# A change to a kernel

A Trainium2 kernel in raw Bass. Each change is traced through the code before it is run; then its result is given, and at the end why.

## The inputs

The reference program's inputs, by name, type and shape:

~~~text
L0_attn_u: float32 [4, 1024, 256]
L0_attn_Wq: float32 [256, 256]
L0_attn_bq: float32 [256]
L0_attn_Wk: float32 [256, 256]
L0_attn_bk: float32 [256]
L0_attn_Wv: float32 [256, 256]
L0_attn_bv: float32 [256]
L0_attn_ssm_k_kernel: float32 [256, 512]
L0_attn_ssm_k_D: float32 [256]
L0_attn_ssm_kernel: float32 [32, 512]
L0_attn_D: float32 [32]
L0_attn_Wo: float32 [256, 256]
L0_attn_bo: float32 [256]
L0_ffn_Wr: float32 [256, 8]
L0_ffn_W1: float32 [8, 256, 1024]
L0_ffn_W2: float32 [8, 1024, 256]
L0_c: float32 [4, 256]
L0_wmod: float32 [256, 1536]
~~~

## The kernel

This version passes the check below. Parts that the changes do not touch are left out, as marked.

~~~python
from contextlib import ExitStack, contextmanager
import numpy as np
import concourse.bass as bass
from concourse import mybir
ALU = mybir.AluOpType
ACT = mybir.ActivationFunctionType
AX = mybir.AxisListType
F32 = mybir.dt.float32
I32 = mybir.dt.int32
U32 = mybir.dt.uint32
F32R = mybir.dt.float32r
P = 128
B, L, D = 4, 1024, 256
TB = L // P
TILES = B * TB
# ... lines 16 to 31 left out
E, F, TOPK = 8, 1024, 2
TOKENS = B * L
CAP = -(-TOKENS * TOPK * 5 // (4 * E))
SLOTS = E * CAP
FC = F // P
BLOCKS = CAP // P
NB = (4, 3, 3)
GROUPS = len(NB)
# ... lines 40 to 45 left out
OUT_ROWS = TOKENS + CAP
LISTS = E * BLOCKS
REST = LISTS - BLOCKS
HALF_ROWS = TOKENS // 2
MAGIC = 12582912.0
FIRST, PAIR, LAST = range(GROUPS), range(GROUPS, 3 * GROUPS), range(GROUPS, 2 * GROUPS)
# ... lines 52 to 58 left out
BITS = 30
# ... lines 60 to 65 left out
def constants():
# ... lines 67 to 73 left out
    token = (np.arange(B)[None, None, :] * L + np.arange(TB)[None, :, None] * P + p[:, None, None]).reshape(P, TILES)
    code = np.where(token < HALF_ROWS, token - HALF_ROWS, token - HALF_ROWS + 1)
    trash = TOKENS + (np.arange(LISTS)[None, :] % BLOCKS) * P + p[:, None] - HALF_ROWS
    table = np.concatenate([np.tile(np.arange(1, P + 1), (P, 1)), np.tile(np.arange(LISTS), (P, 1)), code, trash], axis=1)
    return {
        "dft": forward,
        "idft": np.ascontiguousarray(forward.T),
        "ident": np.eye(P, dtype=np.float32),
        "sign": np.stack([1.0 - 2.0 * (p % 2), 2.0 * (p % 2) - 1.0], 1).astype(np.float32),
        "group_ones": same.astype(np.float32),
        "group_before": (same & (p[:, None] < p[None, :])).astype(np.float32),
        "digit_int": np.tile(np.append(4 ** np.arange(BITS // 2 - 1, -1, -1)[:, None] * np.arange(1, 4), [0, 0, 0]).astype(np.int32), (P, 1)),
        "expert_id": np.tile(np.arange(E, dtype=np.float32), (P, 1)),
        "slot_base": ((p // 16) * CAP).astype(np.float32)[:, None],
# ... lines 88 to 92 left out
    def link(self, instruction):
        self.n += 1
        instruction.then_inc(self.sem, 1)
        self.eng.wait_ge(self.sem, self.base + self.n)
# ... lines 97 to 104 left out
def adaln_block(nc, u, w_qkv, b_all, k_taps, kD, ssm, sD, w_out, Wr, W1, W2, cT, wmod, K, out):
    with ExitStack() as ctx:
        def sb(name, shape, dt=F32):
            return ctx.enter_context(nc.sbuf_tensor(name, shape, dt))
        def sem(name):
            return ctx.enter_context(nc.semaphore(name))
        qkv = sb("qkv", [P, TILES, WIDE])
        qkv_at = nc.sbuf_base - 4 * TILES * WIDE
        arena = sb("arena", [P, ARENA])
        arena_at = nc.sbuf_base - 4 * ARENA
        qkv_r = nc.alloc_sbuf_tensor_at("qkv_rounded", [P, TILES, WIDE], F32R, offset=qkv_at)
        arena_r = nc.alloc_sbuf_tensor_at("arena_rounded", [P, ARENA], F32R, offset=arena_at)
        ps = ctx.enter_context(nc.psum_tensor("ps", [P, 8, BANK], F32))
        def parts(name, start, shape):
            size = int(np.prod(shape[1:]))
            return parts_at(name, (start, start + size), shape)
        def parts_at(name, starts, shape):
            return [nc.alloc_sbuf_tensor_at(f"{name}_{part}", shape, F32R, offset=arena_at + 4 * start)
                    for start, part in zip(starts, ("high", "low"))]
        def region(start, size):
            return arena[:, start:start + size]
        R1, R2, FT, IT, KK0, WO0, WQ0, MA0, BI0, T0 = (
# ... lines 127 to 129 left out
        kk_parity = region(T0 + 1024, 2048)
        wmod_a = region(T0 + 1024, DC * 2 * D).rearrange("p (c n) -> p c n", c=DC)
        wmod_b = region(IT, DC * 4 * D).rearrange("p (c n) -> p c n", c=DC)
        ssm_pad = region(T0 + 3072, PAD)
# ... lines 134 to 137 left out
        h_full = [region(T0 + BANK * i, BANK) for i in range(2)]
# ... lines 139 to 146 left out
        kk_real, kk_imag = (region(start, 1024).rearrange("p (j e) -> p j e", j=JR) for start in (KK0 + 2304, T0 + 3072))
        parity_spec = [region(start, 2048).rearrange("p (j h e) -> p j h e", j=JT, h=2) for start in (T0 + 1024, R2, FT + 2048)]
        spec = region(R1, 2048).rearrange("p (j h e) -> p j h e", j=JT, h=2)
        folded = [[region(start + 1024 * parity, 1024).rearrange("p (j h e) -> p j h e", j=JP, h=2) for parity in range(2)]
                  for start in (T0 + 1024, IT + 2048, KK0)]
        folded_1 = [region(start, 1024).rearrange("p (j h e) -> p j h e", j=JP, h=2) for start in (T0, MA0 + PAD)]
        tmp = [region(R1 + 2048 + 1024 * i, 1024).rearrange("p (j h e) -> p j h e", j=JR, h=2) for i in range(2)]
        k_stage = region(R2 + 2048, 2048).rearrange("p (c e) -> p c e", c=TB)
        kv_buf = [region(R1 + 2048 * i, 2048).rearrange("p (t j i) -> p t j i", t=TILES, i=NJ) for i in range(2)]
# ... lines 156 to 158 left out
        qy = [region(T0 + 512 * g, 512).rearrange("p (t j i) -> p t j i", t=2 * B, i=NJ) for g in range(4)]
# ... lines 160 to 164 left out
        bo_gated = region(T0 + 3072, B * D).rearrange("p (b n) -> p b n", b=B)
        group_ones_r = arena_r[:, KK0 + 3968:KK0 + 3968 + P]
        routing = region(MA0, 2048).rearrange("p (a t e) -> p a t e", a=8, t=TILES)
        logits, _, top_v, top_f, first, second, routed, slot_t = (routing[:, a] for a in range(8))
        both = routing[:, 4:6]
        probs = qkv[:, :, 3 * D:WIDE]
        gate_l = region(T0, 256)
        is_gt = region(T0 + 256, 256)
        is_eq = region(T0 + 512, 256)
        scan = region(T0 + 768, 256)
        rank = region(T0 + 1024, 256)
        keep = region(T0 + 1280, 256)
        ones_l = region(T0 + 1536, 256)
        junk = [region(T0 + start, 256) for start in (1792, 3072, 3328)]
        picked = region(T0 + 2048, 256).rearrange("p (t e) -> p t e", t=TILES)
        top_i = region(T0 + 2304, 256).bitcast(U32).rearrange("p (t e) -> p t e", t=TILES)
        gate_cols = region(T0 + 2816, 256).rearrange("p (r e b q) -> p r e b q", r=2, e=E, b=B)
# ... lines 182 to 193 stand in the diff
        code_of = [arena_r[:, start:start + TILES * REST].rearrange("p (t n) -> p t n", n=REST)
                   for start in (KK0 + TILES * BLOCKS, IT)]
        w_raw = [qkv[:, 16 * i:16 * i + 16, 0:D] for i in range(2)]
        w1_parts = [parts(f"w1_{i}", start, [P, DC * F]) for i, start in enumerate((R1, IT))]
        w2_parts = [arena_r[:, FT:FT + 4096].rearrange("p (a f d) -> p a f d", a=2, d=D),
                    qkv_r[:, 0:16, 2 * D:3 * D].rearrange("p (a f) d -> p a f d", a=2)]
        hid_parts = parts("hidden", KK0, [P, FC * BANK])
        xeT_parts = [[arena_r[:, R2 + 1024 * (2 * a + dc) + 256:R2 + 1024 * (2 * a + dc) + 768] for dc in range(DC)]
                     for a in range(2)]
        y_sb = [region(R2 + 1024 * i, D) for i in range(RING)]
        gate_rows, x_rows, prob_rows = (qkv[:, 16:16 + BLOCKS, lo:hi] for lo, hi in ((D, 2 * D), (2 * D, 3 * D), (3 * D, WIDE)))
        turned_marks = [region(R2 + 768 + 1024 * i, P) for i in range(2)]
        ident = sb("ident_sb", [P, P])
        group_ones = sb("group_ones_sb", [P, P])
        group_before = sb("group_before_sb", [P, P])
        sign = sb("sign_sb", [P, 2])
        eps = sb("eps", [P, 1])
        unread = sb("unread", [P, 1])
        c_sb = sb("c_sb", [P, DC, B])
        c_exp = sb("c_exp", [P, DC, B])
        siluT = sb("siluT", [P, DC, B])
        modT = sb("modT", [P, 4, DC, B])
        stats = sb("stats", [P, TB, 6])
        mean_var = sb("mean_var", [P, TB, 2])
        std = sb("std", [P, TB])
        shift = sb("shift", [P, TB])
        wr_sb = sb("wr_sb", [P, DC, E])
        sD_sb = sb("sD_sb", [HEADS, 1])
        digit_int = sb("digit_int_sb", [P, 3 * BITS // 2 + 3], I32)
        reached = sb("reached", [P, 3])
        expert_id = sb("expert_id_sb", [P, E])
        slot_base = sb("slot_base_sb", [P, 1])
        theta = sb("theta", [P, 1], I32)
        base = sb("base", [P, 3], I32)
# ... lines 228 to 236 stand in the diff
        chain_v, chain_g = sem("vector_chain"), sem("gpsimd_chain")
        idle_set, x_half_in, var_half, std_half, shift_half, h_half, wmod_late_in = (
            sem(n) for n in ("idle_set", "x_half_in", "var_half", "std_half", "shift_half", "h_half", "wmod_late_in"))
        consts_in, c_in, w_qkv_in, kk_in, kD_in, ssm_in, wmod_in, bias_in, dft_in, idft_in = (
            sem(n) for n in ("consts_in", "c_in", "w_qkv_in", "kk_in", "kD_in", "ssm_in", "wmod_in",
                             "bias_in", "dft_in", "idft_in"))
        eps_set, exp_c, siluT_ready, modT_psum, modT_ready, mod_psum, mod_read, mod_ready, mod_out = (
            sem(n) for n in ("eps_set", "exp_c", "siluT_ready", "modT_psum", "modT_ready", "mod_psum", "mod_read",
                             "mod_ready", "mod_out"))
        ident_in, wo_in = sem("ident_in"), sem("wo_in")
        kkT_ready, kk_spec_psum, ssm_ready, ssm_out = (
            sem(n) for n in ("kkT_ready",
                             "kk_spec_psum", "ssm_ready", "ssm_out"))
# ... lines 250 to 272 left out
        centred, exp_done, gate_ready, gateT_psum, count_ready, count_psum, slots_ready, slotT_psum = (
            sem(n) for n in ("centred", "exp_done", "gate_ready", "gateT_psum", "count_ready",
                             "count_psum", "slots_ready", "slotT_psum"))
        w_high, w_low, xeT_high, xeT_low, hid_high, hid_low = (
            sem(n) for n in ("w_high", "w_low", "xeT_high", "xeT_low", "hid_high", "hid_low"))
        waited, table_in, gates_out, rows_out, x2_out = (
            sem(n) for n in ("waited", "table_in", "gates_out", "rows_out", "x2_out"))
        mark_psum, mark_copied = sem("mark_psum"), sem("mark_copied")
        lanes_ready, codes_ready, code_psum, rest_copied, from_ready, to_ready = (
            sem(n) for n in ("lanes_ready", "codes_ready", "code_psum", "rest_copied", "from_ready", "to_ready"))
# ... lines 283 to 289 left out
        def rows_of(b, lo, hi):
            return tile_view[:, :, bass.ds(b, 1), lo:hi].rearrange("p t o n -> p t (o n)")
        def mod_of(table, b, m, shape):
            return table[:, bass.ds(b, 1), m, :].to_broadcast(shape)
# ... lines 294 to 297 left out
        def backwards(v):
            last = v[:, v.shape[1] - 1:v.shape[1]]
            return bass.AP(last.tensor, last.offset, [last.ap[0], [-1, v.shape[1]]])
# ... lines 301 to 311 left out
        def join_parities(dst, src):
            even, odd = (parity_tiles(src, o) for o in range(2))
            nc.vector.tensor_tensor(dst[:, 0:JR // 2], even, odd, ALU.add)
            return nc.vector.tensor_tensor(dst[:, JR // 2:JR], even, odd, ALU.subtract)
# ... lines 316 to 321 left out
        def turned_half(link):
            nc.vector.scalar_tensor_tensor(s_re[:, :, 1], s_im[:, :, 0], sign[:, 1:2], s_re[:, :, 1], ALU.mult, ALU.add)
            link(nc.vector.scalar_tensor_tensor(s_im[:, :, 1], s_re[:, :, 0], sign[:, 0:1], s_im[:, :, 1], ALU.mult, ALU.add))
        def taps_of(unit):
            return (part[:, :, columns(unit)].unsqueeze(2).to_broadcast([P, JR, 2, COLS]) for part in (kk_real, kk_imag))
        def real_products(link, unit):
            k_re, k_im = taps_of(unit)
            nc.vector.tensor_tensor(t0, k_re, s_re, ALU.mult)
            link(nc.vector.tensor_tensor(t1, k_im, s_im, ALU.mult))
        def real_difference(link):
            link(nc.vector.tensor_tensor(t0, t0, t1, ALU.subtract))
        def imaginary_products(link, unit):
            k_re, k_im = taps_of(unit)
            nc.vector.tensor_tensor(t1, k_re, s_im, ALU.mult)
            link(nc.vector.tensor_tensor(s_re, k_im, s_re, ALU.mult))
        def imaginary_sum(link):
            link(nc.vector.tensor_tensor(s_im, t1, s_re, ALU.add))
        def folded_product(dve, link, unit):
            if unit >= 3:
                dve.wait_ge(conv_psum, CT * (unit - 2))
            for parity, op in enumerate((ALU.add, ALU.subtract)):
# ... lines 343 to 354 left out
        def at(pair, k):
            e, g = pair * 2 + k // GROUPS, k % GROUPS
            return e, g, pair * 2 * GROUPS + k, pair * 2 * BLOCKS + k // GROUPS * BLOCKS + FIRST_BLOCK[g], k // GROUPS * BLOCKS + FIRST_BLOCK[g]
        block = ctx.enter_context(nc.Block())
        @block.sync
        def _(sp):
# ... lines 361 to 365 left out
            sp.dma_start(ident[:], K["ident"]).then_inc(ident_in, 16)
            sp.dma_start(wqkvT, w_qkv.rearrange("(c p) n -> p c n", p=P)).then_inc(w_qkv_in, 16)
            sp.dma_start(x_buf[1], u_tiles[1]).then_inc(x_in[1], 16)
            sp.dma_start(bias, b_all.to_broadcast([P, 4 * D])).then_inc(bias_in, 16)
# ... lines 370 to 375 left out
            for dst, name in ((sign, "sign"), (group_ones, "group_ones"),
                              (group_before, "group_before"), (digit_int, "digit_int"),
                              (expert_id, "expert_id"),
                              (slot_base, "slot_base")):
                sp.dma_start(dst[:], K[name]).then_inc(consts_in, 16)
# ... lines 381 to 406 left out
            for h in range(HEADS):
# ... lines 408 to 410 left out
                if h == 1:
                    sp.dma_start(woT, w_out.rearrange("(c p) n -> p c n", p=P)).then_inc(wo_in, 16)
                    for b in range(B):
                        sp.dma_start(mod_d[:, b].rearrange("p m d -> p (m d)"),
                                     mod_dram[b:b + 1, :].to_broadcast([P, 4 * D])).then_inc(mod_d_in, 16)
                if h == 3:
                    sp.wait_ge(mod_d_in, 16 * B)
                if 4 <= h < 4 + B:
                    sp.dma_start(row_tiles[h - 4, :, :, 0:D],
                                 mod_d[:, h - 4, 3:4, :].to_broadcast(ALL)).then_inc(gates_out, 16)
# ... lines 421 to 437 left out
            for b in range(B):
                if b == 0:
                    sp.wait_ge(attn_psum, B)
                    sp.dma_start(table, K["table"]).then_inc(table_in, 16)
# ... lines 442 to 450 left out
        def _(pool):
# ... lines 452 to 457 left out
            nc.gpsimd.tensor_tensor(ssm_pad[0:HEADS, TOEP - 1:TOEP], ssm_pad[0:HEADS, TOEP - 1:TOEP], sD_sb[:],
                                    ALU.add).then_inc(ssm_ready, 2)
            pool.wait_ge(w_qkv_high, 1)
            nc.gpsimd.tensor_tensor(wqkv_parts[0][1][:], wqkvT[:, 0], wqkv_parts[0][0][:].bitcast(F32),
                                    ALU.subtract).then_inc(w_qkv_low, 1)
            for b in range(B):
                for g in range(4):
                    high, low = (hT_parts[b % 2][a][:, g % 2, g // 2 * BANK:(g // 2 + 1) * BANK] for a in range(2))
                    pool.wait_ge(hT_high, 4 * b + g + 1)
                    nc.gpsimd.tensor_tensor(low, h_full[g % 2], high.bitcast(F32), ALU.subtract).then_inc(hT_low, 1)
                    if b == 0 and g == 1:
                        pool.wait_ge(kk_in, 16)
                        pool.wait_ge(kD_in, 16)
                        nc.gpsimd.tensor_tensor(kkT[0:1, 0, :], kkT[0:1, 0, :], kD_row[0:1, :], ALU.add).then_inc(kkT_ready, 1)
            with pool.Fori(0, HEADS // 2) as hh:
                for s in range(2):
                    h = hh * 2 + s
                    pool.wait_ge(toep_high, h + 1)
                    nc.gpsimd.tensor_tensor(toep_parts[s][1][:], backwards(toep_raw[s]), toep_parts[s][0][:].bitcast(F32),
                                            ALU.subtract).then_inc(toep_low, 1)
                    for g in range(4):
                        pool.wait_ge(kv_high, 4 * h + g + 1)
                        quarter = slice(512 * g, 512 * g + 512)
                        nc.gpsimd.tensor_tensor(kv_parts[s][1][:, quarter], kv_flat[s][:, quarter],
                                                kv_parts[s][0][:, quarter].bitcast(F32), ALU.subtract).then_inc(kv_low, 1)
            def weights_low(e, pieces):
                q = e % 2
                for piece in pieces:
                    pool.wait_ge(w_high, PIECES * e + piece + 1)
                    nc.gpsimd.tensor_tensor(w_piece(q, 1, piece), raw_piece(q, piece), w_piece(q, 0, piece).bitcast(F32),
                                            ALU.subtract).then_inc(w_low, 1)
            def gather(e, g):
                for j in range(FIRST_BLOCK[g], FIRST_BLOCK[g] + NB[g]):
                    column = e * BLOCKS + j
# ... lines 492 to 494 left out
            def add_rows(e, g):
                for j in range(FIRST_BLOCK[g], FIRST_BLOCK[g] + NB[g]):
                    column = e * BLOCKS + j
# ... lines 498 to 501 left out
                    nc.gpsimd.indirect_dma_start(
                        out[:, :], bass.IndirectOffsetOnAxis(ap=to_row[:, column:column + 1], axis=0),
                        y_sb[column % RING], None, compute_op=ALU.add).then_inc(added[column % RING], 16)
# ... lines 505 to 521 left out
            for i in range(RING):
                pool.wait_ge(added[i], 16 * len(range(i, LISTS, RING)))
        @block.scalar
        def _(act):
            def copy(dst, src):
                return nc.scalar.activation(dst, src, ACT.Copy)
# ... lines 528 to 630 left out
            copy(group_ones_r, group_ones[:]).then_inc(ones_ready, 1)
# ... lines 632 to 652 left out
            for k, width in enumerate((BLOCKS, REST)):
# ... lines 654 to 659 left out
            def groups(pair, ks):
                for k in ks:
# ... lines 662 to 667 left out
                    if ks is not LAST or g < GROUPS - 1:
                        turned(n + 1)
                    if ks is not LAST:
                        kk = k // GROUPS + 1
                        pieces = (PIECES_OF_FIRST if ks is FIRST else PIECES_OF)[g]
# ... lines 673 to 675 left out
                    for t in range(NB[g]):
                        i = (local + t) % RING
                        act.wait_ge(ye_psum, kb + t + 1)
                        if ks is not FIRST or local + t >= RING:
                            act.wait_ge(added[i], (pair * (2 * BLOCKS // RING) + (local + t) // RING) * 16)
# ... lines 681 to 683 left out
            groups(0, FIRST)
# ... lines 685 to 688 left out
        def _(dve):
            chain = Chain(dve, chain_v)
            link = chain.link
            def tt(o, a, b_, op):
                return nc.vector.tensor_tensor(o, a, b_, op)
# ... lines 694 to 700 left out
            def finish_stats(b):
# ... lines 702 to 710 left out
                nc.vector.scalar_tensor_tensor(shift[:, first:TB], mean_var[:, first:TB, 0], -1.0, std[:, first:TB],
                                               ALU.mult, ALU.mult).then_inc(x_shift_ready, 1)
                dve.wait_ge(x_shift_ready, b + 1)
            def first_half_stats():
# ... lines 715 to 724 left out
                nc.vector.scalar_tensor_tensor(shift[:, 0:TB // 2], mean_var[:, 0:TB // 2, 0], -1.0, std[:, 0:TB // 2],
                                               ALU.mult, ALU.mult).then_inc(shift_half, 1)
                dve.wait_ge(shift_half, 1)
            def h_rows(b, pieces=range(4)):
                for g in pieces:
# ... lines 730 to 733 left out
                    nc.vector.tensor_scalar(h_full[g % 2], ps[:, g], modT[:, 2, dc, b:b + 1], modT[:, 0, dc, b:b + 1],
                                            ALU.mult, ALU.add).then_inc(h_full_ready, 1)
            def clamp(m):
                v = mod_row[0:B, m * D:(m + 1) * D]
                link(nc.vector.tensor_scalar(clamp_b[0:B, :], v, -1.0, None, ALU.mult))
                nc.vector.tensor_scalar(clamp_a[0:B, :], v, 0.0, 2.0, ALU.is_ge, ALU.mult)
                link(tt(clamp_b[0:B, :], clamp_b[0:B, :], v, ALU.max))
                nc.vector.tensor_scalar_max(clamp_b[0:B, :], clamp_b[0:B, :], 0.25)
                link(nc.vector.tensor_scalar_add(clamp_a[0:B, :], clamp_a[0:B, :], -1.0))
                link(tt(v, clamp_a[0:B, :], clamp_b[0:B, :], ALU.mult))
# ... lines 744 to 752 left out
            def taps_joined():
# ... lines 754 to 756 left out
                for dst, part in ((kk_real, real), (kk_imag, imag)):
                    last = join_parities(dst.unsqueeze(2), kk_parity_view[:, part])
                link(last)
                dve.sem_inc(taps_ready, 1)
            def qkv_rows(b, t):
                dve.wait_ge(qkv_psum, TB * b + t + 1)
                bank = 4 + 2 * (t % 2)
                tt(qkv[:, t * B + b, 0:3 * D], ps[:, bank:bank + 2].rearrange("p a n -> p (a n)")[:, 0:3 * D], bias[:, 0:3 * D],
                   ALU.add).then_inc(qkv_ready, 1)
# ... lines 766 to 805 left out
            tt(siluT[:], c_sb[:], c_exp[:], ALU.mult).then_inc(siluT_ready, 1)
# ... lines 807 to 817 left out
            tt(wqkv_parts[1][1][:], wqkvT[:, 1], wqkv_parts[1][0][:].bitcast(F32), ALU.subtract).then_inc(w_qkv_low, 1)
# ... lines 819 to 863 left out
            def first_products(h, b):
                k_i = tile_view[:, :, b, h * NJ + 2 * D:(h + 1) * NJ + 2 * D].unsqueeze(2).to_broadcast([P, TB, NJ, NJ])
                v_j = tile_view[:, :, b, h * NJ + D:(h + 1) * NJ + D].unsqueeze(3).to_broadcast([P, TB, NJ, NJ])
                return tt(kv_buf[h][:, b::B], k_i, v_j, ALU.mult)
            def products(h, s):
                for g in range(4):
                    tiles = slice(8 * g, 8 * g + 8)
                    k_i = qkv[:, tiles, bass.ds(h * NJ + 2 * D, NJ)].unsqueeze(2).to_broadcast([P, 8, NJ, NJ])
                    v_j = qkv[:, tiles, bass.ds(h * NJ + D, NJ)].unsqueeze(3).to_broadcast([P, 8, NJ, NJ])
                    tt(kv_buf[s][:, tiles], k_i, v_j, ALU.mult).then_inc(kv_ready, 1)
            def gate_and_sum(h, s):
                for g in range(4):
                    tiles = slice(8 * g, 8 * g + 8)
                    q_i = qkv[:, tiles, bass.ds(h * NJ, NJ)].unsqueeze(2).to_broadcast([P, 8, NJ, NJ])
                    dve.wait_ge(mix_psum, 4 * h + g + 6)
                    tt(qy[g], ps[:, 4 * s + g].rearrange("p (t j i) -> p t j i", t=8, i=NJ), q_i,
                       ALU.mult).then_inc(mix_read, 1)
                    dve.wait_ge(mix_read, 4 * h + g + 1 + 8)
                    dve.sem_inc(waited, 1)
                    nc.vector.tensor_reduce(qkv[:, tiles, bass.ds(h * NJ, NJ)],
                                            qy[g], AX.X, ALU.add).then_inc(head_summed, 1)
# ... lines 885 to 899 left out
            tt(bo_gated, bias[:, 3 * D:4 * D].unsqueeze(1).to_broadcast([P, B, D]), mod_d[:, :, 0, :], ALU.mult).then_inc(bo_ready, 1)
            gate_and_sum(HEADS - 2, 0)
            for b in range(B):
                tt(wo_gated[:, b], woT, mod_d[:, b, 0:1, :].to_broadcast([P, DC, D]), ALU.mult).then_inc(wo_ready, 1)
            gate_and_sum(HEADS - 1, 1)
            def add_bias(b):
                dve.wait_ge(bo_ready, 1)
                dve.wait_ge(x_again_in[b % 2], 16 * (b // 2 + 1))
                tt(x_again[b % 2], x_again[b % 2], bo_gated[:, b:b + 1, :].to_broadcast(ALL), ALU.add).then_inc(x_ready, 1)
            def residual(b):
# ... lines 910 to 912 left out
                tt(rows_of(b, D, 2 * D), att, x_again[b % 2], ALU.add).then_inc(x2_ready, 1)
# ... lines 914 to 925 left out
                nc.vector.scalar_tensor_tensor(shift[:], mean_var[:, :, 0], -1.0, std[:], ALU.mult, ALU.mult).then_inc(shift_ready, 1)
                dve.wait_ge(shift_ready, b + 1)
            def of_row(v, b):
                return v.rearrange("p (t b) e -> p t b e", b=B)[:, :, b] if len(v.shape) == 3 else v.rearrange("p (t b) -> p t b", b=B)[:, :, b]
            ROUTES = [P, TB, E]
            def centre_logits(b):
# ... lines 932 to 936 left out
                tt(row, row, greatest.unsqueeze(2).to_broadcast(ROUTES), ALU.subtract).then_inc(centred, 1)
            def choose_experts(b):
                prob, total, lower = of_row(probs, b), of_row(row_sum, b), of_row(row_max, b)
                dve.wait_ge(exp_done, b + 1)
                link(nc.vector.tensor_reduce(total, prob, AX.X, ALU.add))
                link(nc.vector.reciprocal(total, total))
                link(tt(prob, prob, total.unsqueeze(2).to_broadcast(ROUTES), ALU.mult))
                for t in range(b, TILES, B):
                    last = nc.vector.max(top_v[:, t, :], probs[:, t, :])
                link(last)
                for t in range(b, TILES, B):
# ... lines 948 to 951 left out
                ids = expert_id[:].unsqueeze(1).to_broadcast(ROUTES)
                for which, op in ((lower, ALU.min), (total, ALU.max)):
                    last = tt(which, index[:, :, 0], index[:, :, 1], op)
                link(last)
                for which, mask in ((lower, first), (total, second)):
                    last = tt(of_row(mask, b), ids, which.unsqueeze(2).to_broadcast(ROUTES), ALU.is_equal)
                link(last)
                gate, mark = of_row(picked, b), of_row(routed, b)
                link(tt(mark, of_row(first, b), of_row(second, b), ALU.add))
                link(tt(gate, prob, mark, ALU.mult))
                link(nc.vector.tensor_scalar_add(mark, mark, -1.0))
                for r in range(2):
                    last = tt(gate_cols[:, r, :, b].rearrange("p e q -> p q e"), gate[:, r::2], mark[:, r::2], ALU.add)
                last.then_inc(gate_ready, 1)
            add_bias(0)
            add_bias(1)
            residual(0)
            residual(1)
            for b in range(B):
                if b == B - 1:
                    choose_experts(b - 1)
                if b + 2 < B:
                    add_bias(b + 2)
                centre_logits(b)
                if b + 2 < B:
                    residual(b + 2)
                    choose_experts(b)
            choose_experts(B - 1)
# ... lines 980 to 985 stand in the diff
            link(nc.vector.tensor_copy(gate_l, ps[:, 0, 0:256]))
            with chain.loop(BITS // 2 // ROUNDS, 4 * ROUNDS) as turn:
                for i in range(ROUNDS):
                    n = turn * ROUNDS + i
                    link(tt(cand[:], base[:], accepted[:].to_broadcast([P, 3]), ALU.bitwise_or))
                    for d in range(3):
                        last = nc.vector.tensor_scalar(junk[d], gate_l, cand[:, d:d + 1].bitcast(F32), None, ALU.is_ge, ALU.add,
                                                       accum_out=count[:, d:d + 1])
                    last.then_inc(count_ready, 1)
                    link(tt(theta[:], theta[:], accepted[:], ALU.bitwise_or))
                    tt(base[:], theta[:].to_broadcast([P, 3]), digit_int[:, bass.ds(n * 3 + 3, 3)], ALU.bitwise_or)
                    dve.wait_ge(count_psum, n + 1)
                    link(nc.vector.scalar_tensor_tensor(reached[:], ps[:, 1, 0:3], float(CAP), cand[:].bitcast(F32),
                                                        ALU.is_ge, ALU.mult))
# ... lines 1000 to 1022 stand in the diff
                src = ps[:, 2, par * P:(par + 1) * P].rearrange("p (e b q) -> p q b e", e=E, b=B)
                last = nc.vector.tensor_copy(dst, src)
            link(last)
            link(tt(chosen, slot_t.unsqueeze(1).to_broadcast([P, 2, TILES, E]), both, ALU.mult))
# ... lines 1027 to 1049 stand in the diff
                nc.vector.tensor_scalar(late, v, 0.0, -1.0, ALU.is_gt, ALU.mult)
                link(nc.vector.scalar_tensor_tensor(none, v, 0.0, trash[:, lo:hi], ALU.is_equal, ALU.mult))
                nc.vector.scalar_tensor_tensor(from_row[:, lo:hi], v, float(HALF_ROWS), late, ALU.add, ALU.add).then_inc(from_ready, 1)
                link(tt(none, none, late, ALU.add))
                nc.vector.scalar_tensor_tensor(to_row[:, lo:hi], v, float(HALF_ROWS), none, ALU.add, ALU.add).then_inc(to_ready, 1)
            def weights_low(pieces):
# ... lines 1056 to 1068 stand in the diff
            dve.wait_ge(code_psum, 2)
            nc.vector.tensor_copy(code_rest[:, 0:REST], ps[:, 5, 2 * P:2 * P + REST]).then_inc(rest_copied, 1)
            def turned(n):
                for dc in range(DC):
# ... lines 1073 to 1079 stand in the diff
                link(tt(code_rest[:, 0:REST], code_rest[:, 0:REST], ps[:, 3, 0:REST], ALU.add))
                row_numbers(code_rest[:, 0:REST], BLOCKS, LISTS)
            def groups(pair, ks):
                for k in ks:
                    e, g, n, kb, local = at(pair, k)
                    width = NB[g] * P
                    for f in range(FC):
                        dve.wait_ge(hid_high, FC * n + f + 1)
                        nc.vector.scalar_tensor_tensor(hid_parts[1][:, BANK * f:BANK * f + width], ps[:, f % 4, 0:width], 0.0,
                                                       hid_parts[0][:, BANK * f:BANK * f + width].bitcast(F32),
                                                       ALU.max, ALU.subtract).then_inc(hid_low, 1)
                    if ks is not LAST or g < GROUPS - 1:
                        turned(n + 1)
                    if ks is FIRST and g == 0:
                        second_choices()
                    for t in range(NB[g]):
                        i, block = (local + t) % RING, FIRST_BLOCK[g] + t
                        dve.wait_ge(ye_part, kb + t + 1)
                        nc.vector.scalar_tensor_tensor(y_sb[i], ps[:, 4 + (local + t) % 2, 0:D], prob_rows[:, block, bass.ds(e, 1)],
                                                       y_sb[i], ALU.mult, ALU.add).then_inc(ye_sum, 1)
                        dve.wait_ge(ye_sum, kb + t + 1)
                        tt(y_sb[i], y_sb[i], gate_rows[:, block], ALU.mult).then_inc(ye_ready, 1)
                    if ks is FIRST and g == 0:
                        rest_of_rows()
            turned(0)
            groups(0, FIRST)
# ... lines 1106 to 1109 left out
        def _(pe):
            mm, transpose = nc.tensor.matmul, nc.tensor.transpose
            pe.wait_ge(idle_set, 1)
            for _ in range(5):
                mm(ps[:, 7, :], idle[:, 0:P], idle, start=True, stop=True)
            pe.wait_ge(siluT_ready, 1)
            pe.wait_ge(wmod_in, 16)
            def modulation_columns(i, w, lo):
                for dc in range(DC):
                    for c in range(DC):
                        last = mm(modT_ps[:, i, dc], w[:, c, lo + dc * P:lo + (dc + 1) * P], siluT[:, c, :],
# ... lines 1121 to 1124 left out
            def late_modulation():
# ... lines 1126 to 1129 left out
                for a in range(2):
                    for c in range(DC):
                        last = mm(ps[0:B, 1 + a, :], siluT[:, c, :], wmod_b[:, c, a * BANK:(a + 1) * BANK],
                                  start=c == 0, stop=c == DC - 1)
                    last.then_inc(mod_psum, 1)
            def taps_spectrum():
# ... lines 1136 to 1138 left out
                for j in range(JP):
                    for parity in range(2):
                        for c in range(parity, CT, 2):
                            last = mm(ps[:, j, parity * D:(parity + 1) * D], dft[:, c, j * P:(j + 1) * P], kkT[:, c, :],
# ... lines 1143 to 1145 left out
            def h_transposes(b, pieces=range(4)):
# ... lines 1147 to 1154 left out
                for g in pieces:
# ... lines 1156 to 1158 left out
                    for t in range(4):
                        last = transpose(ps[:, g, t * P:(t + 1) * P],
                                         x_buf[b % 2][:, half * 4 + t, dc * P:(dc + 1) * P], ident[:])
                    last.then_inc(hT_psum, 1)
            def qkv_products(b, tiles):
                pe.wait_ge(hT_low, 4 * b + 2 * (tiles[0] // (TB // 2)) + 2)
                for tb in tiles:
# ... lines 1166 to 1170 left out
                    for lo, hi, times in ((0, 512, in_order), (512, 768, every_other)):
                        for dc in range(DC):
                            for i, (a, x) in enumerate(PASSES):
                                last = mm(ps[:, bank + lo // BANK, 0:hi - lo], hT_parts[b % 2][a][:, dc, times],
                                          wqkv_parts[dc][x][:, lo:hi], start=dc == 0 and i == 0, stop=dc == DC - 1 and i == 2)
# ... lines 1176 to 1179 left out
            for _ in range(FILL_FIRST):
                mm(ps[:, 7, :], idle[:, 0:P], idle, start=True, stop=True)
            pe.wait_ge(w_qkv_low, 2)
            def forward(unit):
# ... lines 1184 to 1186 left out
                for j in range(JP):
                    pe.wait_ge(spec_ready, JP * unit + j + 1)
                    for parity in range(2):
                        for c in range(parity, CT, 2):
                            e = slice(2 * D + columns(unit).start, 2 * D + columns(unit).stop)
                            halves = tile_view[:, c::CT, b, e]
                            last = mm(ps[:, j, parity * D:(parity + 1) * D].rearrange("p (h e) -> p h e", h=2),
                                      dft[:, c, j * P:(j + 1) * P], halves, start=c == parity, stop=c == CT - 2 + parity)
                    last.then_inc(spec_psum, 1)
            def inverse(unit):
                pe.wait_ge(qkv_ready, TB * B)
                for i, c in enumerate(BY_PARITY):
# ... lines 1199 to 1201 left out
                    for j in range(JP):
                        last = mm(ps[:, 4 + c, 0:D].rearrange("p (h e) -> p h e", h=2), idft[:, j, c * P:(c + 1) * P],
# ... lines 1204 to 1235 left out
            for _ in range(FILL_HEADS):
                mm(ps[:, 0, 0:P], group_ones[:], ident[:], start=True, stop=True)
            with pe.Fori(0, HEADS // 2) as hh:
                for s in range(2):
                    h = hh * 2 + s
                    pe.wait_ge(toep_low, h + 1)
                    for g in range(4):
# ... lines 1243 to 1245 left out
                        for o in range(OFFS):
                            lo = max(2 * g, o)
                            if lo <= 2 * g + 1:
                                steps.append((o, lo))
                        for n, (o, lo) in enumerate(steps):
                            cnt = (2 * g + 2 - lo) * B
                            src = slice((lo - o) * B * 64, (lo - o) * B * 64 + cnt * 64)
                            for i, (a, x) in enumerate(PASSES):
                                last = mm(ps[:, 4 * s + g, (lo - 2 * g) * B * 64:BANK],
# ... lines 1255 to 1257 left out
            def y_transposes(b):
                for g in range(4):
# ... lines 1260 to 1264 left out
                    for t in range(4):
                        tb = (g % 2) * 4 + t
                        last = transpose(ps[:, g % 2, t * P:(t + 1) * P],
                                         tile_view[:, tb, b, (g // 2) * P:(g // 2 + 1) * P], ident[:])
                    last.then_inc(yT_psum, 1)
            def attention_out(b):
# ... lines 1271 to 1276 left out
                for tb in range(TB):
                    for cc in range(DC):
                        last = mm(ps[:, 4 + tb // 2, (tb % 2) * D:(tb % 2 + 1) * D], yT[:, cc, tb * P:(tb + 1) * P],
                                  wo_gated[:, b, cc, :], start=cc == 0, stop=cc == DC - 1)
                last.then_inc(attn_psum, 1)
            def h2_transposes(b):
                if 1 <= b < B - 1:
                    pe.wait_ge(logit_ready, b)
                for g in range(4):
# ... lines 1286 to 1290 left out
                    for t in range(4):
                        last = transpose(ps[:, 2 + g % 2, t * P:(t + 1) * P],
                                         tile_view[:, half * 4 + t, b, 2 * D + dc * P:2 * D + (dc + 1) * P], ident[:])
                    last.then_inc(h2T_psum, 1)
            def router(b):
                for tb in range(TB):
                    if tb % 4 == 0:
                        pe.wait_ge(h2T_ready, 4 * b + tb // 2 + 2)
                    for cc in range(DC):
                        last = mm(ps[:, LOGIT_BANK[b], tb * E:(tb + 1) * E], h2T[b][:, cc, tb * P:(tb + 1) * P], wr_sb[:, cc, :],
# ... lines 1301 to 1313 left out
            for par in range(2):
                cols = gate_cols[:, par].rearrange("p e b q -> p (e b q)")
                last = transpose(ps[:, 0, par * P:(par + 1) * P], cols, ident[:])
            last.then_inc(gateT_psum, 1)
            def rows_back(n):
                b, m = n // 4, n % 4
                if n >= 2:
                    pe.wait_ge(h2_ready, n - 1)
                for t in range(2):
                    for dc in range(DC):
                        last = transpose(ps[:, 6 + m % 2, t * D + dc * P:t * D + (dc + 1) * P],
                                         h2T[b][:, dc, (2 * m + t) * P:(2 * m + t + 1) * P], ident[:])
                last.then_inc(h2_psum, 1)
            rows_back(0)
            pe.wait_ge(ones_ready, 1)
            for i in range(BITS // 2):
                pe.wait_ge(count_ready, i + 1)
# ... lines 1331 to 1340 stand in the diff
            last.then_inc(slotT_psum, 1)
            def mark_rows(bank, codes, lanes, width, by_chunk):
                for t in range(TILES):
                    if by_chunk and t % 8 == 0:
                        pe.wait_ge(lanes_ready, t // 8 + 1)
                    end = mm(ps[:, bank, 0:width], lanes(t), codes[:, t], start=t == 0, stop=t == TILES - 1)
                end.then_inc(code_psum, 1)
            def mark_rows_turned(k, bank, codes, width, by_chunk):
                for t in range(TILES):
                    if by_chunk and t % 8 == 0:
                        pe.wait_ge(lanes_ready, t // 8 + 1)
                    end = mm(ps[0:width, bank, 0:P], codes[:, t], lane_first[:, t], start=t == 0, stop=t == TILES - 1)
                end.then_inc(mark_psum, 1)
                pe.wait_ge(mark_copied, k + 1)
                transpose(ps[:, bank, 2 * P:2 * P + width], turned_marks[k][0:width, :], ident[0:width, 0:width]).then_inc(code_psum, 1)
            def of_second(t):
                return lane_second[:, t // 2, t % 2]
            pe.wait_ge(codes_ready, 1)
            mark_rows_turned(0, 4, code_0, BLOCKS, True)
            pe.wait_ge(codes_ready, 2)
            mark_rows_turned(1, 5, code_of[0], REST, False)
            def transpose_rows(e, g):
                pe.wait_ge(xe_in[g], 16 * NB[g] * (e + 1))
                for dc in range(DC):
                    for t in range(NB[g]):
                        last = transpose(ps[:, 6 + dc, t * P:(t + 1) * P],
                                         x_rows[:, FIRST_BLOCK[g] + t, dc * P:(dc + 1) * P], ident[:])
                last.then_inc(xeT_psum, 1)
            def groups(pair, ks):
                for k in ks:
                    e, g, n, kb, local = at(pair, k)
                    q, width = k // GROUPS % 2, NB[g] * P
                    if g == 0:
                        pe.wait_ge(w_low, PIECES * (e + 1) - (PIECES // 2 if ks is FIRST else 0))
                    pe.wait_ge(xeT_low, DC * (n + 1))
# ... lines 1376 to 1381 stand in the diff
                            for i, (a, x) in enumerate(PASSES):
                                last = mm(ps[:, f % 4, 0:width], w1_parts[q][a][:, dc * F + f * P:dc * F + (f + 1) * P],
                                          xeT_parts[x][dc][:, 0:width],
                                          start=dc == 0 and i == 0, stop=dc == DC - 1 and i == 2)
                        last.then_inc(hid_psum, 1)
                    if ks is not LAST or g < GROUPS - 1:
                        transpose_rows(e + (g + 1) // GROUPS, (g + 1) % GROUPS)
                    if ks is FIRST and g == 0:
                        pe.wait_ge(w_low, PIECES)
                    for t in range(NB[g]):
                        bank = 4 + (local + t) % 2
                        if ks is not FIRST or local + t >= 2:
                            pe.wait_ge(ye_sum, kb + t - 1)
                        for f in range(FC):
# ... lines 1396 to 1398 left out
                            mm(ps[:, bank].rearrange("p (a d) -> p a d", a=2), high, w2_parts[q][:, :, f], start=f == 0, stop=False)
                            last = mm(ps[:, bank, 0:D], low, w2_parts[q][:, 0, f], start=False, stop=f == FC - 1)
                        last.then_inc(ye_psum, 1)
                    if ks is FIRST and g == 0:
                        pe.wait_ge(lanes_ready, 8)
                        pe.wait_ge(codes_ready, 3)
                        mark_rows(3, code_of[1], of_second, REST, False)
            transpose_rows(0, 0)
            groups(0, FIRST)
# ... lines 1408 to 1410 left out
def kernel(**inputs):
# ... lines 1412 to 1433 left out
    for name, a in laid_out.items():
        a = np.ascontiguousarray(a)
        arrays[f"in_{name}"] = a
        args.append(nc.dram_tensor(f"in_{name}", a.shape, mybir.dt.from_np(a.dtype), kind="ExternalInput").ap())
    for name, a in constants().items():
        arrays[f"const_{name}"] = a
        tables[name] = nc.dram_tensor(f"const_{name}", a.shape, mybir.dt.from_np(a.dtype), kind="ExternalInput").ap()
# ... lines 1441 to 1444 left out
~~~

## The check

Each version is built for the chip and then run in the instruction-level simulator with its race detector on. The run must end, and the outputs must be finite and agree with the reference within bounds. A version can fail by a data race, a semaphore race, a deadlock, NaN or inf, wrong values, a read of memory that it has not written, or a refusal by the build. The simulator fills memory that was never written with NaN and refuses most reads of bytes that still belong to an earlier tile. The race detector takes semaphore waits and drains, with what follows from them, as order. Queue order serves between TensorE's matmuls and transposes, except in the row-tile case below; on another engine it does not order a compute instruction's write after an earlier compute instruction's read, whatever the distance. It also counts as data races, when nothing orders them, two engines on one PSUM bank and 32-partition quadrant, reads included; two matmuls from different row tiles of one tiling mode into one bank and quadrant; and two Pool instructions in which different Q7 cores both read or both write the same 16 partitions, the cores being counted from each operand's start partition. A wait on an engine's compute instruction covers its earlier compute instructions. Most reads of SBUF or PSUM bytes last written under another tensor's name are refused, padding included.

## Change 1, to the kernel above

~~~diff
--- before.py
+++ after.py
@@ -182,12 +182,14 @@
         row_max, row_sum = (region(T0 + 2560 + TILES * i, TILES) for i in range(2))
         chosen = region(T0 + 2048, 512).rearrange("p (r t e) -> p r t e", r=2, t=TILES)
         slot = region(T0 + 2656, 64).rearrange("p (r t) -> p r t", r=2)
-        slot_hi, slot_lo = (region(T0 + 1280 + 64 * i, 64).rearrange("p (r t) -> p r t", r=2) for i in range(2))
+        slot_hi = region(T0 + 1280, 64).rearrange("p (r t) -> p r t", r=2)
         code_rest, after_half, unused = (region(T0 + start, LISTS) for start in (1408, 1536, 1616))
         table = region(T0 + 3584, P + 2 * LISTS + TILES)
         lane, block_id, code, trash = (table[:, lo:hi] for lo, hi in (
             (0, P), (P, P + LISTS), (P + LISTS, P + LISTS + TILES), (P + LISTS + TILES, P + 2 * LISTS + TILES)))
         from_row, to_row = (region(T0 + 3904 + LISTS * i, LISTS).bitcast(U32) for i in range(2))
+        slot_hi_ps, slot_lo_ps = (ps[:, 3, 64 * i:64 * i + 64].rearrange("p (r t) -> p r t", r=2) for i in range(2))
+        code_ps = ps[:, 3, 128:128 + TILES]
         lane_first = arena_r[:, IT:IT + 4096].rearrange("p (t n) -> p t n", n=P)
         lane_second = qkv_r[:, 16:32, 0:D].rearrange("p t (o n) -> p t o n", n=P)
         code_0 = arena_r[:, KK0:KK0 + TILES * BLOCKS].rearrange("p (t n) -> p t n", n=BLOCKS)
@@ -228,9 +230,7 @@
         cand = sb("cand", [P, 3], I32)
         accepted = sb("accepted", [P, 1], I32)
         count = sb("count", [P, 4], F32R)
-        need = sb("need", [P, 1])
-        row_total = sb("row_total", [P, 1])
-        before = sb("before", [P, 1])
+        last_slot = sb("last_slot", [P, 1])
         mod_dram = nc.dram_tensor("mod_scratch", [B, 4 * D], F32)
         ssm_dram = nc.dram_tensor("ssm_scratch", [HEADS, PAD], F32)
         row_dram = nc.dram_tensor("row_scratch", [TOKENS, ROW], F32)
@@ -980,6 +980,7 @@
             nc.vector.tensor_copy(count[:, 3:4], eps[:])
             nc.vector.memset(theta[:], 0)
             nc.vector.memset(ones_l, 1.0)
+            nc.vector.tensor_scalar_add(last_slot[:], slot_base[:], float(CAP))
             nc.vector.memset(accepted[:], 0)
             nc.vector.tensor_copy(base[:], digit_int[:, 0:3])
             dve.wait_ge(gateT_psum, 1)
@@ -1000,23 +1001,18 @@
                     link(nc.vector.tensor_reduce(accepted[:].bitcast(F32), reached[:], AX.X, ALU.max))
             link(tt(theta[:], theta[:], accepted[:], ALU.bitwise_or))
             th = theta[:].bitcast(F32)
-            nc.vector.tensor_scalar(is_gt, gate_l, th, None, ALU.is_gt, ALU.add,
-                                    accum_out=count[:, 0:1]).then_inc(count_ready, 1)
-            link(nc.vector.tensor_scalar(is_eq, gate_l, th, None, ALU.is_equal, ALU.add, accum_out=row_total[:]))
+            nc.vector.tensor_scalar(is_gt, gate_l, th, None, ALU.is_gt, ALU.add, accum_out=count[:, 0:1])
+            nc.vector.tensor_scalar(is_eq, gate_l, th, None, ALU.is_equal, ALU.add,
+                                    accum_out=count[:, 1:2]).then_inc(count_ready, 1)
+            dve.wait_ge(count_ready, BITS // 2 + 1)
+            nc.vector.tensor_tensor_scan(scan, ones_l, is_gt, 0.0, ALU.mult, ALU.add)
+            link(nc.vector.tensor_tensor_scan(keep, ones_l, is_eq, 0.0, ALU.mult, ALU.add))
             dve.wait_ge(count_psum, BITS // 2 + 1)
-            link(nc.vector.tensor_scalar(need[:], ps[:, 1, 0:1], -1.0, float(CAP), ALU.mult, ALU.add))
-            nc.vector.tensor_tensor_scan(scan, ones_l, is_eq, 0.0, ALU.mult, ALU.add).then_inc(count_ready, 1)
-            dve.wait_ge(count_ready, BITS // 2 + 2)
-            dve.wait_ge(count_psum, BITS // 2 + 2)
-            link(nc.vector.tensor_copy(before[:], ps[:, 1, 0:1]))
-            link(nc.vector.scalar_tensor_tensor(rank, scan, before[:], is_eq, ALU.add, ALU.subtract))
-            link(nc.vector.scalar_tensor_tensor(rank, rank, need[:], is_eq, ALU.is_lt, ALU.mult))
-            link(tt(keep, is_gt, rank, ALU.add))
-            link(nc.vector.tensor_tensor_scan(scan, ones_l, keep, 0.0, ALU.mult, ALU.add))
-            nc.vector.tensor_copy(row_total[:], scan[:, 255:256]).then_inc(count_ready, 1)
-            dve.wait_ge(count_psum, BITS // 2 + 3)
-            link(nc.vector.tensor_scalar(before[:], ps[:, 1, 0:1], slot_base[:], None, ALU.add))
-            nc.vector.scalar_tensor_tensor(rank, scan, before[:], keep, ALU.add, ALU.mult).then_inc(slots_ready, 1)
+            nc.vector.scalar_tensor_tensor(scan, scan, ps[:, 1, 4:5], is_gt, ALU.add, ALU.mult)
+            link(nc.vector.scalar_tensor_tensor(keep, keep, ps[:, 1, 5:6], is_eq, ALU.add, ALU.mult))
+            link(tt(scan, scan, keep, ALU.add))
+            nc.vector.scalar_tensor_tensor(rank, scan, last_slot[:], scan, ALU.is_le, ALU.mult).then_inc(slots_ready, 1)
+            dve.wait_ge(table_in, 16)
             dve.wait_ge(slotT_psum, 1)
             for par in range(2):
                 dst = slot_t.rearrange("p (q r b) e -> p q r b e", r=2, b=B)[:, :, par]
@@ -1027,23 +1023,24 @@
             link(nc.vector.tensor_reduce(slot, chosen, AX.X, ALU.add))
             link(nc.vector.tensor_scalar(slot_hi, slot, 1.0 / P, -(P + 1) / 2 / P, ALU.mult, ALU.add))
             link(nc.vector.tensor_scalar_add(slot_hi, slot_hi, MAGIC))
+            nc.vector.tensor_scalar_add(slot_hi_ps, slot_hi, -MAGIC)
             link(nc.vector.tensor_scalar_add(slot_hi, slot_hi, -MAGIC))
-            link(nc.vector.scalar_tensor_tensor(slot_lo, slot_hi, -float(P), slot, ALU.mult, ALU.add))
-            dve.wait_ge(table_in, 16)
-            def mark_codes(dst, r, lo, hi):
+            nc.vector.tensor_copy(code_ps, code)
+            link(nc.vector.scalar_tensor_tensor(slot_lo_ps, slot_hi, -float(P), slot, ALU.mult, ALU.add))
+            def mark_codes(dst, slots, numbers, lo, hi):
                 shape = [P, TILES, hi - lo]
-                link(tt(dst, block_id[:, lo:hi].unsqueeze(1).to_broadcast(shape), slot_hi[:, r].unsqueeze(2).to_broadcast(shape),
+                link(tt(dst, block_id[:, lo:hi].unsqueeze(1).to_broadcast(shape), slots.unsqueeze(2).to_broadcast(shape),
                         ALU.is_equal))
-                tt(dst, dst.bitcast(F32), code.unsqueeze(2).to_broadcast(shape), ALU.mult).then_inc(codes_ready, 1)
+                tt(dst, dst.bitcast(F32), numbers.unsqueeze(2).to_broadcast(shape), ALU.mult).then_inc(codes_ready, 1)
             def mark_lanes(r, c):
                 if r:
                     dst, shape = lane_second[:, 4 * c:4 * c + 4], [P, 4, 2, P]
                     lanes = lane.unsqueeze(1).unsqueeze(1).to_broadcast(shape)
-                    slots = slot_lo[:, 1, 8 * c:8 * c + 8].rearrange("p (t o) -> p t o", o=2).unsqueeze(3).to_broadcast(shape)
+                    slots = slot_lo_ps[:, 1, 8 * c:8 * c + 8].rearrange("p (t o) -> p t o", o=2).unsqueeze(3).to_broadcast(shape)
                 else:
                     dst, shape = lane_first[:, 8 * c:8 * c + 8], [P, 8, P]
                     lanes = lane.unsqueeze(1).to_broadcast(shape)
-                    slots = slot_lo[:, 0, 8 * c:8 * c + 8].unsqueeze(2).to_broadcast(shape)
+                    slots = slot_lo_ps[:, 0, 8 * c:8 * c + 8].unsqueeze(2).to_broadcast(shape)
                 tt(dst, lanes, slots, ALU.is_equal).then_inc(lanes_ready, 1)
             def row_numbers(v, lo, hi):
                 late, none = after_half[:, lo:hi], unused[:, lo:hi]
@@ -1056,13 +1053,13 @@
                 for piece in pieces:
                     dve.wait_ge(w_high, piece + 1)
                     tt(w_piece(0, 1, piece), raw_piece(0, piece), w_piece(0, 0, piece).bitcast(F32), ALU.subtract).then_inc(w_low, 1)
-            mark_codes(code_0, 0, 0, BLOCKS)
+            mark_codes(code_0, slot_hi_ps[:, 0], code_ps, 0, BLOCKS)
             for c in range(4):
                 mark_lanes(0, c)
             weights_low(range(PIECES // 2))
             dve.wait_ge(code_psum, 1)
             row_numbers(ps[:, 4, 2 * P:2 * P + BLOCKS], 0, BLOCKS)
-            mark_codes(code_of[0], 0, BLOCKS, LISTS)
+            mark_codes(code_of[0], slot_hi_ps[:, 0], code_ps, BLOCKS, LISTS)
             for c in range(4):
                 mark_lanes(1, c)
             weights_low(range(PIECES // 2, PIECES))
@@ -1073,7 +1070,7 @@
                     dve.wait_ge(xeT_high, DC * n + dc + 1)
                     tt(xeT_parts[1][dc], ps[:, 6 + dc], xeT_parts[0][dc].bitcast(F32), ALU.subtract).then_inc(xeT_low, 1)
             def second_choices():
-                mark_codes(code_of[1], 1, BLOCKS, LISTS)
+                mark_codes(code_of[1], slot_hi[:, 1], code, BLOCKS, LISTS)
             def rest_of_rows():
                 dve.wait_ge(code_psum, 3)
                 dve.wait_ge(rest_copied, 1)
@@ -1331,10 +1328,9 @@
                 mm(ps[:, 1, 0:4], group_ones_r, count[:], start=True, stop=True).then_inc(count_psum, 1)
                 rows_back(i + 1)
             pe.wait_ge(count_ready, BITS // 2 + 1)
-            mm(ps[:, 1, 0:4], group_ones_r, count[:], start=True, stop=True).then_inc(count_psum, 1)
-            for n in (2, 3):
-                pe.wait_ge(count_ready, BITS // 2 + n)
-                mm(ps[:, 1, 0:1], group_before[:], row_total[:], start=True, stop=True).then_inc(count_psum, 1)
+            mm(ps[:, 1, 4:6], group_before[:], count[:, 0:2].bitcast(F32), start=True, stop=False)
+            mm(ps[:, 1, 5:6], group_ones[:], count[:, 0:1].bitcast(F32), start=False, stop=False)
+            mm(ps[:, 1, 4:6], ident[:], slot_base[:].to_broadcast([P, 2]), start=False, stop=True).then_inc(count_psum, 1)
             pe.wait_ge(slots_ready, 1)
             for par in range(2):
                 last = transpose(ps[:, 2, par * P:(par + 1) * P], rank[:, par * P:(par + 1) * P], ident[:])
@@ -1376,6 +1372,9 @@
                     for f in range(FC):
                         if f >= 4:
                             pe.wait_ge(hid_low, FC * n + f - 3)
+                        if ks is FIRST and g == 0 and f == 3:
+                            pe.wait_ge(lanes_ready, 8)
+                            pe.wait_ge(codes_ready, 2)
                         if ks is FIRST and g == 1 and f == 3:
                             pe.wait_ge(from_ready, 2)
                         for dc in range(DC):
~~~

### Trace

**Step 1: the hunks in order.**
- Views: `slot_lo` leaves SBUF. `slot_hi` stays at T0+1280 (64 words). New `slot_hi_ps`, `slot_lo_ps` and `code_ps` cover columns 0:64, 64:128 and 128:160 of PSUM bank 3.
- Small tensors: `need`, `row_total` and `before` go, `last_slot` [P,1] comes.
- `last_slot` = `slot_base` + CAP is written on VectorE.
- Ranking: `count[:, 1:2]` takes the equal count, and two scans run into `scan` and `keep`. Bank 1 columns 4 and 5 are read as pointer scalars. `count_ready` ends at 16 and `count_psum` at 16. The `table_in` wait moves up.
- Slot split: one added write to `slot_hi_ps`, a copy to `code_ps`, and `slot_lo_ps` as an output. `mark_codes` and `mark_lanes` take the new sources.
- Calls: code_0 and code_of[0] read PSUM, while `second_choices` reads SBUF `slot_hi` and `code`.
- TensorE: three matmuls on bank 1 columns 4:6 replace three on columns 0:4.
- TensorE: waits on `lanes_ready` 8 and `codes_ready` 2 before f == 3 of the first group.

**Step 2: counters.** BITS is 30, so the loop raises `count_ready` and `count_psum` to 15 each. The `is_eq` instruction makes `count_ready` 16, and both VectorE and TensorE wait for 16. The last of the three matmuls makes `count_psum` 16, which VectorE waits for. The former values 17 and 18 have no waiter or setter left in the printed lines. These counters agree.

**Step 3: accumulation in bank 1.** The first matmul has `start=True` on 4:6, which clears the bits of the whole bank and writes both columns. The second adds the group total of greater values to column 5. The third adds `slot_base` to both through `ident`, with a broadcast moving operand [P,2]. Does the clear hurt columns 0:3? Their last reader is the `reached` instruction, which is linked before `count_ready` reaches 16, so no reader remains. All three matmuls use full 128-row operands, so no row tiles differ. `count` is read through a bitcast of its own tensor.

**Step 4: ranking values.** For a greater entry, scan + earlier rows + base is its 1-based slot. For an equal entry, column 5 adds all the greater ones of the group. Entries outside both masks stay 0, and 0 passes `is_le` but multiplies to 0. Slots above base + CAP become 0. So the capacity is kept as before.

**Step 5: order inside the ranking.** The scans write `scan` and `keep`, and the link on the second covers both. Each following in-place instruction reads its own buffer, its mask and its pointer scalar in bank 1: the first writes `scan`, the second writes `keep`, and neither reads the other's output. The link on the second covers the pair, then `tt(scan, scan, keep)` is linked. `last_slot` was written long before, with many links between. `slot_base` on VectorE needs `consts_in`; that wait lies in lines left out.

**Step 6: the slot split.** The lines run:
`link(nc.vector.tensor_scalar_add(slot_hi, slot_hi, MAGIC))`
`nc.vector.tensor_scalar_add(slot_hi_ps, slot_hi, -MAGIC)`
`link(nc.vector.tensor_scalar_add(slot_hi, slot_hi, -MAGIC))`
The first is complete before the second issues, because `link` increments `chain_v` and waits for it. The second reads 64 words at T0+1280 on all partitions. It has no increment, and no wait follows it. The third writes those same 64 words.

Does anything order that write after that read? The `wait_ge` inside `link` comes after its own instruction, so the third instruction's wait lies behind its write. No `dve.wait_ge` or drain stands between the two. They sit on one VectorE queue, but under the stated check queue order there does not order a write after an earlier read. The Trainium skill's VectorE page describes the pipeline drain as a start-to-start gap and not a data-visibility fence. The pair is an unordered read and write of `slot_hi`.

**Step 7: could the pair be harmless by address?** The second writes PSUM and the third SBUF, but the overlap is on the second's input and the third's output: same tensor `arena`, same range. For contrast, `turned_half` has two instructions with no link between them, the first reading half 0 of `s_im` and the second writing half 1, so they are disjoint. `clamp` rewrites `v` only after linked instructions cover its readers. Nothing comparable protects `slot_hi`.

**Step 8: the following pair.** `tensor_copy(code_ps, code)` and the write of `slot_lo_ps` touch disjoint columns, and the second is linked. That link covers the writes of `slot_hi_ps` and `code_ps` before `mark_codes` reads them. It comes too late for the pair of step 6.

**Step 9: operand rules.** Each PSUM write is fp32, a 4-byte dtype, as the PSUM page of the Trainium skill requires of VectorE. `mark_codes` has one PSUM input per instruction (`slots`, then `numbers`), and `mark_lanes` has one. The limit of one PSUM tensor input holds.

**Step 10: bank 3 against TensorE and ScalarE.** The first later TensorE write there is f == 3 of group 0. Bank-3 readers are the calls for code_0 and code_of[0] and eight `mark_lanes`, giving `codes_ready` 2 and `lanes_ready` 8. TensorE waits for both. No cycle appears: after `codes_ready` 2, the four `mark_lanes(1, c)` have no waits. `second_choices` runs after bank 3 is reused and reads SBUF, and `rest_of_rows` waits for `code_psum` 3. Earlier h2 transposes used banks 2 and 3; the ScalarE lines that empty them are left out, though the logits built from them precede this point.

**Step 11: weighing.** Arithmetic, counters, operands and bank 3 hold on the printed lines. The one fault is the unlinked read of `slot_hi` followed at once by its in-place overwrite. It lies in straight-line code and is present on every schedule, before any output depends on it. The forecast is a data race reported between those two VectorE instructions.

Verdict before the run: it fails with a data race (chance of passing: 6 in 100).

### Result

The version passed the check. It also gave the right result on a Trainium2 chip.

## Why change 1 passed

A near version failed with a data race:

~~~text
RaceCondition: Single-core race (core 0)
READ(arena) without proper synchronization with prior op WRITE(arena) which is DVE instruction #1004, but this READ is only synchronized with DVE instructions through #1003.
Prior Instruction I-3564 : DVE TensorScalarPtr wait:S[vector_chain]>=204 out=[dt.float32@arena_set+23808:[[27648, 128], [1, 256]], dt.float32r@count_set:[[4, 128], [1, 1]]] in=[dt.float32@arena_set+23552:[[27648, 128], [1, 256]], dt.float32@theta_set:[[1, 128], [1, 1]]] op0=AluOpType.is_gt reverse0=False op1=AluOpType.add reverse1=False apply_transpose=False is_tensor_scalar_addr=False is_scalar_tensor_tensor=False is_tensor_tensor_scan=False negate_second_output=False 
[cut]
~~~

From that version to this one:

~~~diff
--- before.py
+++ after.py
@@ -1005,4 +1005,5 @@
             nc.vector.tensor_scalar(is_eq, gate_l, th, None, ALU.is_equal, ALU.add,
                                     accum_out=count[:, 1:2]).then_inc(count_ready, 1)
+            dve.wait_ge(count_ready, BITS // 2 + 1)
             nc.vector.tensor_tensor_scan(scan, ones_l, is_gt, 0.0, ALU.mult, ALU.add)
             link(nc.vector.tensor_tensor_scan(keep, ones_l, is_eq, 0.0, ALU.mult, ALU.add))
~~~

The narrowest printed place is the start of the ranking. `scan` and `keep` are computed from `is_gt` and `is_eq`, whose two producers carry no `link`; only the `is_eq` instruction increments `count_ready`, to 16. The line `dve.wait_ge(count_ready, BITS // 2 + 1)` makes VectorE wait for that instruction. By the check's rule, a wait on an engine's compute instruction covers its earlier compute instructions, so `is_gt` is covered too.

The near version lacks only this line. Its message names prior DVE #1004, op `is_gt`, writing 256 words at arena offset 23808, which is 256 past its `gate_l` input at 23552, so the output is the `is_gt` buffer. The read is synchronized only through #1003; the reader is likely the first scan. The `count_psum` wait comes after both scans and cannot help. The VectorE page also says the drain does not make a same-engine read-after-write safe.

In bank 3, `slot_hi_ps`, `slot_lo_ps` and `code_ps` are kept from TensorE's fourth product bank by its waits for `lanes_ready` 8 and `codes_ready` 2.

The `slot_hi` read and following in-place write were not reported. Neither the message nor a printed line explains that.

The trace in hindsight. Step 6 led to a wrong forecast. It quoted `nc.vector.tensor_scalar_add(slot_hi_ps, slot_hi, -MAGIC)` and the in-place write after it, found no wait between, and called the pair an unordered read and write, which Step 11 turned into a forecast of a reported data race. Its reading of the lines is correct and follows the check's wording; the run reported nothing, and no printed code shows why. The VectorE page has the drain hold the next op until the pipe empties, but adds that an op that is not held starts earlier, so it does not settle the pair. Step 11 called this pair the one fault and left only 6 in 100 for a pass; that weighing was wrong.

Step 5 missed the place the near version shows. It took up the scans' outputs and their `link`, but not who orders the writes of `is_gt` and `is_eq` before the scans read them. Step 2 counted the wait for 16 without tying it to those reads. The two unlinked producers and the added wait right behind them show that dependency before any run. Steps 3, 4, 9 and 10 hold on the printed lines.

To carry over. When a change reorders VectorE instructions so that a consumer now directly follows unlinked producers, find the wait that covers each producer's write before the read; a later wait on another engine's result does not serve.
